# A change to a kernel

A Trainium2 kernel in raw Bass. Each change is traced through the code before it is run; then its result is given, and at the end why.

## The inputs

From the reference program:

~~~python
kernel_name = 'mk_decoder_postln_d1_seqx_r8_e7f242'
~~~

The reference program's inputs, by name, type and shape:

~~~text
x: float32 [32, 128, 128]
ctx_1024: float32 [32, 77, 128]
L0_attn_Wq: float32 [128, 128]
L0_attn_bq: float32 [128]
L0_attn_Wk: float32 [128, 128]
L0_attn_bk: float32 [128]
L0_attn_Wv: float32 [128, 128]
L0_attn_bv: float32 [128]
L0_attn_Wo: float32 [128, 128]
L0_attn_bo: float32 [128]
L0_xattn_W_Q: float32 [16, 128, 64]
L0_xattn_W_K: float32 [16, 128, 64]
L0_xattn_W_V: float32 [16, 128, 64]
L0_xattn_W_O: float32 [1024, 128]
L0_ffn_Wr: float32 [128, 8]
L0_ffn_W1: float32 [8, 128, 512]
L0_ffn_b1: float32 [8, 512]
L0_ffn_W2: float32 [8, 512, 128]
L0_ffn_b2: float32 [8, 128]
~~~

## The kernel

This version passes the check below. Parts that the changes do not touch are left out, as marked.

~~~python
from collections import namedtuple
from contextlib import ExitStack
import concourse.bass as bass
from concourse import mybir
ALU = mybir.AluOpType
ACT = mybir.ActivationFunctionType
AX = mybir.AxisListType
F32 = mybir.dt.float32
F32R = mybir.dt.float32r
BF16 = mybir.dt.bfloat16
I32 = mybir.dt.int32
P = 128
B = 32
PAIRS = B // 2
KEYS = 77
HEADS = 16
DK = 64
HK = HEADS * KEYS
CH = -(-HK // P)
HKP = CH * P
# ... lines 21 to 30 stand in the diff
ROW = P + E
RING_BANKS = 4
PHASES = 4
KEYS_MAIN = 64
KEYS_REST = KEYS - KEYS_MAIN
REST = 8 * KEYS_REST
# ... lines 37 to 88 left out
TOKENS = B * P
TOPK = max(4, -(-2 * TOKENS // E))
SB = TOPK // P
# ... lines 92 to 109 left out
def bank_of(at, name):
    return SLOT[at.first % PHASES][name] % RING_BANKS
# ... lines 112 to 114 left out
    bank = bank_of(at, name)
# ... lines 116 to 125 left out
def wait(eng, sem, count):
    if isinstance(count, int) and count <= 0:
        return
    eng.wait_ge(sem, count)
# ... lines 130 to 134 left out
    def at(p, first, nth, turn=None):
# ... lines 136 to 143 left out
def decoder_layer(nc, x, ctx_1024, ctx_rest, WqWkWo, Wv, bqkv, bo, W_Q, W_K, W_V, W_O, Wr, W1, b1, W2, b2, out):
    ctx = ExitStack()
    with ctx:
        def sb(name, shape, dt=F32):
            return ctx.enter_context(nc.sbuf_tensor(name, shape, dt))
        def sem(name):
            return ctx.enter_context(nc.semaphore(name))
        PS = ctx.enter_context(nc.psum_tensor("PS", [P, 8, 512], F32))
        ring = [PS[:, 3 + k, :] for k in range(RING_BANKS)]
        small = PS[:, 7, :]
        ident = sb("ident", [P, P])
# ... lines 155 to 157 left out
        brow = sb("brow", [1, P])
# ... lines 159 to 172 stand in the diff
            halves = [part(f"heads_{k}", [P, 2 * HEADS, P], F32R) for k in ("hi", "lo")]
# ... lines 174 to 209 stand in the diff
        landed = shared3[:, FC * TOPK:FC * TOPK + TOKENS].rearrange("p (b d) -> p b d", b=B)
        VO = [t.rearrange("p (e c d) -> p e c d", e=2, c=CH)
              for t in (VOeven[:, :], shared1[:, 0:2 * HKP])]
# ... lines 213 to 222 stand in the diff
        crcp = sb("crcp", [P, 2, HEADS])
# ... lines 224 to 229 left out
        gates = sb("gates", [P, B, E])
        gmax = sb("gmax", [P, B])
        gsum = sb("gsum", [P, B])
        grcp = sb("grcp", [P, B])
        gatesT = sb("gatesT", [P, 2 * P])
        above = sb("above", [P, 3, 2 * P], BF16)
        count = sb("count", [P, 2, 3 + 4], BF16)
        group = sb("group", [P, P], BF16)
        groupi = sb("groupi", [P, P], I32)
        passed = sb("passed", [P, 3 + 4])
        npassed = sb("npassed", [P, 1])
        nextpat = sb("nextpat", [P, 4], I32)
# ... lines 242 to 245 left out
        thr8 = sb("thr8", [E, E])
        thrb = sb("thrb", [P, E])
        before = sb("before", [P, P], BF16)
        beforef = sb("beforef", [P, P])
# ... lines 250 to 267 stand in the diff
        mvf = sb("mvf", [P, B, 2])
# ... lines 269 to 277 stand in the diff
        wv_in = sem("wv_in")
        small_in = sem("small_in")
        route_in = sem("route_in")
# ... lines 281 to 287 left out
        free = [sem(f"ring_free{k}") for k in range(RING_BANKS)]
# ... lines 289 to 333 left out
        w2_in = sem("w2_in")
# ... lines 335 to 341 stand in the diff
        group_done = sem("group_done")
# ... lines 343 to 356 left out
        idx_done = sem("idx_done")
        gathered = [[sem(f"gathered{b}_{h}") for h in range(SB)] for b in range(3)]
        xeT_full = sem("xeT_full")
        xeT_done = sem("xeT_done")
        hid_full = sem("hid_full")
        hid_done = sem("hid_done")
        ye_full = sem("ye_full")
        ye_added = sem("ye_added")
# ... lines 365 to 370 stand in the diff
        fin_full = sem("fin_full")
# ... lines 372 to 384 left out
        def ring_wait_full(eng, at, name):
            wait(eng, full[bank_of(at, name)], fills_before(at, name) + 1)
        def ring_wait_copied(eng, at, name):
            wait(eng, free[bank_of(at, name)], fills_before(at, name) + 1)
        def last_divided(eng, half, done):
            h, n = HEADS // 2 * half, HEADS // 2
            for at_pn, a, b in ((h * KEYS_MAIN, 0, KEYS_MAIN), (HEADS * KEYS_MAIN + h * KEYS_REST, KEYS_MAIN, KEYS)):
                eng.tensor_tensor(
                    pn[:, 1, at_pn:at_pn + n * (b - a)].rearrange("p (h k) -> p h k", h=n),
                    pc[:, 1, :].rearrange("p (h k) -> p h k", h=HEADS)[:, h:h + n, a:b],
# ... lines 395 to 402 stand in the diff
        FOLD = SETUP.index(("fold", 0))
# ... lines 404 to 448 left out
        def _(sp):
# ... lines 450 to 501 left out
            def step(at):
# ... lines 503 to 517 left out
                if runs("cross", first):
                    clear(p)
# ... lines 520 to 527 stand in the diff
                    store_rest(at, 1)
            sp.wait_ge(consts, 18)
            attention_steps(sp, step)
            sp.dma_start(w1[:, :, :], W1[:, 0:LISTED, :]).then_inc(w1_in, 16)
            sp.dma_start(w2[:, :, :, :], W2[:, 0:LISTED, :, :]).then_inc(w2_in, 16)
            sp.dma_start(b2b[:, :, :].rearrange("p e d -> p (e d)"),
                         b2.rearrange("(a e) d -> a (e d)", a=1).to_broadcast([P, E * P])).then_inc(b2b_in, 16)
# ... lines 535 to 547 left out
            for c in range(B // 4):
# ... lines 549 to 552 left out
                sp.dma_start(out[:, 4 * c:4 * c + 4, :],
# ... lines 554 to 567 stand in the diff
            pool.memset(ones[:, :], 1.0).then_inc(consts, 1)
            pool.wait_ge(consts, 1)
            pool.affine_select(out=ident[:, :], in_=ident[:, :], compare_op=ALU.not_equal, fill=1.0,
# ... lines 571 to 593 left out
            def step(at):
                p, first, nth, turn = at
# ... lines 596 to 601 stand in the diff
# ... lines 602 to 637 left out
                if prep:
                    wait(pool, var1, p + 2)
                    pool.tensor_tensor(rs1[:, :], ve1[:, :], mhalf[:, :], ALU.pow).then_inc(rstd1, 1)
# ... lines 641 to 644 left out
                elif cross:
# ... lines 646 to 660 stand in the diff
            def scatter(e):
# ... lines 662 to 680 stand in the diff
                                   mhalf[:, 0:1].to_broadcast([P, 4]), ALU.pow).then_inc(fin_rstd, 1)
        @block.scalar
        def _(act):
            act.dma_start(brow[:, 0:P], bo.rearrange("(a n) -> a n", a=1)).then_inc(small_in, 16)
            act.dma_start(bcol[:, :], bqkv).then_inc(small_in, 16)
            act.dma_start(wr[:, :], Wr).then_inc(route_in, 16)
# ... lines 687 to 700 left out
            def copy(at, name, dst, src):
                ring_wait_full(act, at, name)
                act.activation(dst, src, ACT.Copy).then_inc(free[bank_of(at, name)], 1)
            def step(at):
                p, first, nth, turn = at
                parity, phase = first % 2, first % PHASES
                def bank(name):
                    return ring[bank_of(at, name)]
# ... lines 709 to 812 left out
                if cross:
                    cross_pT(0)
# ... lines 815 to 821 stand in the diff
# ... lines 822 to 844 left out
            def copy_rows(e, h):
                act.wait_ge(xeT_full, 2 * e + h + 1)
                act.activation(xeT[:, 512 * h:512 * h + 512], PS[:, 3 + h, :], ACT.Copy).then_inc(xeT_done, 1)
            def gelu(k, h, c, bias):
# ... lines 849 to 882 stand in the diff
# ... lines 883 to 912 left out
            def link(i):
                links[0] += 1
                i.then_inc(chain, 1)
                dve.wait_ge(chain, links[0])
# ... lines 917 to 930 left out
            def step(at):
# ... lines 932 to 956 left out
                def last_shifted(k):
# ... lines 958 to 962 left out
                    dve.tensor_tensor(last_part(k, pc[:, 1, :]), s, cmax[:, 1, h].unsqueeze(2).to_broadcast([P, HEADS // 2, KEYS]),
                                      ALU.subtract).then_inc(last_sub, 1)
                def last_sums(k):
                    h = slice(HEADS // 2 * k, HEADS // 2 * (k + 1))
# ... lines 967 to 972 stand in the diff
                    dve.tensor_tensor(r2[:, e, :], ring[bank_of(at, name)][:, 0:P], x1[par][:, e, :],
                                      ALU.add).then_inc(free[bank_of(at, name)], 1)
                    ring_wait_copied(dve, at, name)
                    dve.bn_stats(st2[:, e, :], r2[:, e, :]).then_inc(ln2_steps, 1)
# ... lines 977 to 1003 left out
                def copy(name, dst, src):
                    ring_wait_full(dve, at, name)
                    dve.tensor_copy(dst, src).then_inc(free[bank_of(at, name)], 1)
# ... lines 1007 to 1076 left out
                if post:
# ... lines 1078 to 1083 stand in the diff
                if first == 0:
                    halves_of(at, ("VO first", 3), copy_half)
# ... lines 1086 to 1091 stand in the diff
                    dve.wait_ge(last_rcp, 2)
# ... lines 1093 to 1160 left out
            def make_idx(e):
                dve.wait_ge(list_full, e + 1)
# ... lines 1163 to 1179 stand in the diff
                dve.wait_ge(ye_full, 2 * e + h + 1)
                y = PS[:, 1 + h, :].rearrange("p (s d) -> p s d", d=P)
                dve.tensor_tensor(y, y, b2b[:, e:e + 1, :].to_broadcast([P, 4, P]), ALU.add).then_inc(ye_added, 1)
                dve.wait_ge(ye_added, 2 * e + h + 1)
                for s in range(4 * h, 4 * h + 4):
                    dve.wait_ge(gathered[e % 3][s], 16 * (e // 3 + 1))
                dve.tensor_tensor(ye[:, e % 2, 4 * h:4 * h + 4, :], y,
# ... lines 1187 to 1204 stand in the diff
                if e == 0 and first == 0:
                    dve.wait_ge(fin_x, 16)
                if added[0]:
                    dve.wait_ge(dense_added, added[0])
                for c in range(first, last):
                    dve.wait_ge(landed_in[c], 16 * (e + 1))
                    if e:
# ... lines 1212 to 1229 stand in the diff
                if e + 3 < LISTED:
                    make_idx(e + 3)
                if e >= 2:
                    add_landed(e - 2, 0, B // 8)
# ... lines 1234 to 1257 stand in the diff
                link(i)
                dve.tensor_scalar(vef[:, 4 * c:4 * c + 4], mvf[:, 4 * c:4 * c + 4, 1:2].rearrange("p b a -> p (b a)"), EPS,
# ... lines 1260 to 1268 stand in the diff
        def _(pe):
            pe.wait_ge(consts, 2)
            def keep_warm(n, bank=7):
                for _ in range(n):
# ... lines 1273 to 1278 stand in the diff
                    if SETUP_BANK[earlier] == SETUP_BANK[k]:
                        setup_wait_copied(pe, earlier)
                        break
                bank = PS[:, SETUP_BANK[k], :]
# ... lines 1283 to 1301 left out
            def step(at):
                p, first, nth, turn = at
                parity, phase = first % 2, first % PHASES
                def unit(name):
                    ring_wait_free(pe, at, name)
# ... lines 1307 to 1316 stand in the diff
                        name = ("A", h)
                        done(products(unit(name)[:, 0:4 * KEYS],
                                      ((MT[0][:, h, :], hi), (MT[0][:, h, :], lo), (MT[1][:, h, :], hi))), name)
                def values(name):
                    kind, u = name
                    hi, lo = [t[:, 0 if kind == "VO first" else values_pair(at), :] for t in cmain]
# ... lines 1323 to 1351 left out
                def cross_out(e, par):
                    name = ("AV2", e)
                    bank = unit(name)
                    for c in range(CH):
# ... lines 1356 to 1360 left out
                        i = pe.matmul(bank[:, 0:P], pT[0:rows, e, c * P:(c + 1) * P], VO[par][0:rows, e, c, :],
                                      start=(c == 0), stop=(c == CH - 1))
# ... lines 1363 to 1372 stand in the diff
                    wait(pe, self_free, 3 * (p + 1))
# ... lines 1374 to 1511 left out
            def fold_queries():
# ... lines 1513 to 1517 left out
                pe.matmul(small[:, P + 2:P + 3], wT[:, 0, :], bcol[:, 1:2], start=True, stop=True).then_inc(qk_full, 1)
            fold_queries()
            attention_steps(pe, step)
            for k in range(RING_BANKS):
# ... lines 1522 to 1554 stand in the diff
            for g in range(2):
# ... lines 1556 to 1562 stand in the diff
            for r in range(ROUNDS):
# ... lines 1564 to 1570 stand in the diff
                pe.wait_ge(taken_done, 1 if a == 0 else 2)
                t = taken[:, a:z, :, :].rearrange("p e a b -> p (e a b)")
# ... lines 1573 to 1590 left out
            def transpose_rows(e, h):
                if e:
                    pe.wait_ge(xeT_done, 2 * (e - 1) + h + 1)
                for s in range(4):
                    pe.wait_ge(gathered[e % 3][4 * h + s], 16 * (e // 3 + 1))
                    i = pe.transpose(PS[:, 3 + h, s * P:(s + 1) * P], xg[:, e % 3, 4 * h + s, 0:P], ident[:, :])
                i.then_inc(xeT_full, 1)
            def hidden(e, h):
                pe.wait_ge(xeT_done, 2 * e + h + 1)
                for c in range(FC):
                    k = hidden_before(e) + FC * h + c
                    pe.wait_ge(hid_done, k - len(HID_BANKS) + 1)
# ... lines 1603 to 1632 stand in the diff
            make_list(1)
            dense(FC * 2 * IN_ROUTING - done_so_far[0])
# ... lines 1635 to 1637 left out
            for e in range(LISTED):
                hidden(e, 0)
# ... lines 1640 to 1677 stand in the diff
# ... lines 1678 to 1714 left out
~~~

## The check

Each version is built for the chip and then run in the instruction-level simulator with its race detector on. The run must end, and the outputs must be finite and agree with the reference within bounds. A version can fail by a data race, a semaphore race, a deadlock, NaN or inf, wrong values, a read of memory that it has not written, or a refusal by the build. The simulator fills memory that was never written with NaN and refuses most reads of bytes that still belong to an earlier tile.

## Change 1, to the kernel above

~~~diff
--- before.py
+++ after.py
@@ -21,10 +21,13 @@
 E = 8
 F = 512
 FC = F // P
-LISTED = E - 1
-DENSE = E - 1
-GROUPS_OF_FOUR = B // 4
-IN_ROUTING = 6
+LISTED = E - 2
+DENSES = E - LISTED
+PARTS = DENSES * B // 4
+IN_ROUTING = 8
+BETWEEN = {1: IN_ROUTING, 3: IN_ROUTING + 1}
+AT_END = IN_ROUTING + len(BETWEEN)
+KEPT = 8
 EPS = 1e-5
 SELF_SCALE = -1.0 / 8.0
 CROSS_SCALE = 1.0 / 8.0
@@ -159,14 +162,20 @@
         bcol = sb("bcol", [P, 3])
         wqk = sb("wqk", [P, P])
         bqk = sb("bqk", [P, 2])
-        shared1 = sb("shared1", [P, 3 * SB * ROW])
-        xg = shared1[:, :].rearrange("p (b s n) -> p b s n", b=3, s=SB)
+        shared1 = sb("shared1", [P, 2 * HKP + DENSES * F])
+        xg = shared1[:, 0:3 * SB * ROW].rearrange("p (b s n) -> p b s n", b=3, s=SB)
+        w1d_raw = shared1[:, 2 * HKP:2 * HKP + DENSES * F].rearrange("p (d f) -> p d f", d=DENSES)
         with ExitStack() as set_up_only:
             won = set_up_only.enter_context(nc.sbuf_tensor("won", [P, HEADS // 2, P], F32))
             wheadsT = set_up_only.enter_context(nc.sbuf_tensor("wheadsT", [P, 3, HEADS // 2, P], F32))
-        xall = sb("xall", [P, B, P])
+        xall_hi = sb("xall_hi", [P, B, P], F32R)
         wT = sb("wT", [P, 3, P])
         wvo = sb("wvo", [P, 2, P + 1])
+        xall_lo = sb("xall_lo", [P, B, P], F32R)
+        xall = [xall_hi, xall_lo]
+        wr = sb("wr", [P, E])
+        wrs = [sb(f"wr_{k}", [P, E], F32R) for k in ("hi", "lo")]
+        b1T = sb("b1T", [P, E * FC])
         with ExitStack() as attention:
             def part(name, shape, dt=F32):
                 return attention.enter_context(nc.sbuf_tensor(name, shape, dt))
@@ -174,36 +183,36 @@
             cT = [part(f"cT_{k}", [P, 4 * KEYS], F32R) for k in ("hi", "lo")]
             cmain = [part(f"cmain_{k}", [P, 2, 2 * KEYS_MAIN], F32R) for k in ("hi", "lo")]
             VOeven = part("VOeven", [P, 2 * HKP])
+            xboth = [part(f"xboth{k}", [P, 2, 2, P]) for k in range(2)]
+            xin = [t[:, 0, :, :] for t in xboth]
+            xT = [t[:, 1, :, :] for t in xboth]
+            cin = part("cin", [P, 4 * KEYS])
+            crin = part("crin", [P, REST])
+            crest = [part(f"crest_{k}", [P, REST], F32R) for k in ("hi", "lo")]
+            stage = part("stage", [REST, 2, 4 * P])
+            xbo = part("xbo", [P, 2, P])
+            qT = part("qT", [P, 2, P])
+            vs = part("vs", [P, 2, P + 1])
+            skey = part("skey", [P, 2])
+            smin = part("smin", [P, 2])
+            pself = part("pself", [P, 2, P])
+            ssum = part("ssum", [P, 2])
+            srcp = part("srcp", [P, 2])
+            pselfT = part("pselfT", [P, 2, P])
+            st1 = part("st1", [P, 2, 6])
+            mv1 = part("mv1", [P, 2, 2])
+            ve1 = part("ve1", [P, 2])
+            rs1 = part("rs1", [P, 2])
+            x1 = [part(f"x1_{k}", [P, 2, P]) for k in range(2)]
+            x1T = part("x1T", [P, 2, P])
         MT = [t[:, 0:HEADS, :] for t in halves]
         NN = [t[:, HEADS:2 * HEADS, :] for t in halves]
         fin = sb("fin", [P, B, P])
         w1 = sb("w1", [P, LISTED, F])
         w2 = sb("w2", [P, LISTED, FC, P])
         b2b = sb("b2b", [P, E, P])
-        wr = sb("wr", [P, E])
-        b1T = sb("b1T", [P, E * FC])
-        xboth = [sb(f"xboth{k}", [P, 2, 2, P]) for k in range(2)]
-        xin = [t[:, 0, :, :] for t in xboth]
-        xT = [t[:, 1, :, :] for t in xboth]
-        cin = sb("cin", [P, 4 * KEYS])
-        crin = sb("crin", [P, REST])
-        crest = [sb(f"crest_{k}", [P, REST], F32R) for k in ("hi", "lo")]
-        stage = sb("stage", [REST, 2, 4 * P])
-        xbo = sb("xbo", [P, 2, P])
-        qT = sb("qT", [P, 2, P])
-        vs = sb("vs", [P, 2, P + 1])
-        skey = sb("skey", [P, 2])
-        smin = sb("smin", [P, 2])
-        pself = sb("pself", [P, 2, P])
-        ssum = sb("ssum", [P, 2])
-        srcp = sb("srcp", [P, 2])
-        pselfT = sb("pselfT", [P, 2, P])
-        st1 = sb("st1", [P, 2, 6])
-        mv1 = sb("mv1", [P, 2, 2])
-        ve1 = sb("ve1", [P, 2])
-        rs1 = sb("rs1", [P, 2])
-        x1 = [sb(f"x1_{k}", [P, 2, P]) for k in range(2)]
-        x1T = sb("x1T", [P, 2, P])
+        yd = sb("yd", [P, KEPT, 4 * P])
+        slot = sb("slot", [P, E, 2, B])
         shared3 = sb("shared3", [P, FC * TOPK + TOKENS])
         A = shared3[:, 0:6 * HK].rearrange("p (b n) -> p b n", b=6)
         hid = shared3[:, 0:FC * TOPK].rearrange("p (c t) -> p c t", c=FC)
@@ -213,10 +222,19 @@
         pc = sb("pc", [P, 2, HK])
         onehot = pc[:, :, :].rearrange("p e n -> p (e n)")[:, 0:B * P // 2].bitcast(BF16).rearrange(
             "p (b s) -> p b s", b=B)
+        pc_flat = pc[:, :, :].rearrange("p e n -> p (e n)")
+        hot8 = pc_flat[:, B * P // 2:B * P // 2 + B * SB // 2].bitcast(BF16).rearrange("p (b s) -> p b s", b=B)
+        tokens = pc_flat[:, B * P // 2 + B * SB // 2:B * P // 2 + 3 * B * SB // 2].bitcast(BF16).rearrange(
+            "p (b s a) -> p b s a", b=B, a=2)
         pn = sb("pn", [P, 2, HKP])
+        pn_flat = pn[:, :, :].rearrange("p e n -> p (e n)")
+        sloti, slotlo = [pn_flat[:, 2 * TOPK + E * B * k:2 * TOPK + E * B * (k + 1)].bitcast(I32).rearrange(
+            "p (e b) -> p e b", e=E) for k in range(2)]
         ye = pn[:, :, :].rearrange("p e n -> p (e n)")[:, 0:2 * TOPK].rearrange("p (b s d) -> p b s d", b=2, s=SB)
         pT = sb("pT", [P, 2, HKP])
         xeT = pT[:, 0, 0:TOPK]
+        totals = pT[:, 1, 0:2 * E * B]
+        slot2 = pT[:, 1, 2 * E * B:4 * E * B].rearrange("p (e a b) -> p e a b", e=E, a=2)
         first_rest = pT[0:REST, 1, 0:8 * P].rearrange("p (u n) -> p u n", u=2)
         cmax = sb("cmax", [P, 2, HEADS])
         csum = sb("csum", [P, 2, HEADS])
@@ -250,18 +268,11 @@
         onesb = sb("onesb", [P, P], BF16)
         keep = sb("keep", [P, E, 2 * B])
         taken = sb("taken", [P, E, 2, B], BF16)
-        totals = sb("totals", [P, 2 * E * B])
-        slot = sb("slot", [P, E, 2, B])
-        slot2 = sb("slot2", [P, E, 2, B])
-        sloti = sb("sloti", [P, E, B], I32)
-        slotlo = sb("slotlo", [P, E, B], I32)
         slothi = sb("slothi", [P, E, B], I32)
         iota = sb("iota", [P, P], I32)
         iotab = sb("iotab", [P, B], I32)
         iotap = sb("iotap", [P, 1], I32)
         pcol = sb("pcol", [P, 1])
-        hot8 = sb("hot8", [P, B, SB], BF16)
-        tokens = sb("tokens", [P, B, SB, 2], BF16)
         idx = sb("idx", [P, E, SB], I32)
         zeros = sb("zeros", [P, 2 * P])
         stf = sb("stf", [P, B, 6])
@@ -269,9 +280,9 @@
         vef = sb("vef", [P, B])
         rsf = sb("rsf", [P, B])
         nmf = sb("nmf", [P, B])
-        w1d = sb("w1d", [P, F])
-        w2d = sb("w2d", [P, FC, P])
-        weight = sb("weight", [P, B])
+        w1d = [sb(f"w1d_{k}", [P, DENSES, F], F32R) for k in ("hi", "lo")]
+        w2d = sb("w2d", [P, DENSES, FC, P])
+        weight = sb("weight", [P, DENSES, B])
         self_in = sem("self_in")
         heads_in = [sem(f"heads_in{k}") for k in range(3)]
         wo_in = sem("wo_in")
@@ -335,7 +346,11 @@
         g_sub = sem("g_sub")
         g_exp = sem("g_exp")
         gates_done = sem("gates_done")
-        wd_in = sem("wd_in")
+        w1d_in = sem("w1d_in")
+        w2d_in = sem("w2d_in")
+        w1d_split = sem("w1d_split")
+        wr_split = sem("wr_split")
+        x2T_hi = sem("x2T_hi")
         dense_full = sem("dense_full")
         dense_out = sem("dense_out")
         dense_added = sem("dense_added")
@@ -365,6 +380,8 @@
         ye_done = sem("ye_done")
         cleared = sem("cleared")
         scattered = [sem(f"scattered{k}") for k in range(2)]
+        last_added = sem("last_added")
+        last_bias_added = sem("last_bias_added")
         fin_x = sem("fin_x")
         landed_in = [sem(f"landed_in{c}") for c in range(B // 4)]
         landed_added = sem("landed_added")
@@ -395,8 +412,9 @@
                     crcp[:, 1, h:h + n].unsqueeze(2).to_broadcast([P, n, b - a]), ALU.mult).then_inc(done, 1)
         HID_BANKS = (5, 6)
         def hidden_before(e):
-            return FC * IN_ROUTING + 2 * FC * e + FC * sum(e > k for k in TAIL)
-        TAIL = {1: IN_ROUTING, 2: IN_ROUTING + 1}
+            return FC * IN_ROUTING + 2 * FC * e + FC * sum(e > k for k in BETWEEN)
+        def end_hidden(u):
+            return hidden_before(LISTED) + FC * (u - AT_END)
         CONSTS = 21
         SETUP = [("fold", 0)] + [("M", g) for g in range(4)] + [("N", g) for g in range(4)]
         SETUP_BANK = [0, 1, 2, 0, 1, 2, 0, 1, 2]
@@ -520,8 +538,8 @@
                 if runs("post", first):
                     store(p - 1, 1 - parity)
                 if first == PAIRS - 3:
-                    sp.dma_start(w1d[:, :], W1[:, DENSE, :]).then_inc(wd_in, 16)
-                    sp.dma_start(w2d[:, :, :], W2[:, DENSE, :, :]).then_inc(wd_in, 16)
+                    sp.dma_start(w1d_raw, W1[:, LISTED:E, :]).then_inc(w1d_in, 16)
+                    sp.dma_start(w2d[:, :, :, :], W2[:, LISTED:E, :, :]).then_inc(w2d_in, 16)
                 if runs("rest 1", first):
                     store_rest(at, 0)
                 if runs("rest 2", first):
@@ -554,14 +572,6 @@
                              fin[:, 4 * c:4 * c + 4, :]).then_inc(out_done, 16)
             sp.wait_ge(gates_stored, 16)
             sp.wait_ge(out_done, 16 * (B // 4))
-        def sum_of(b):
-            return PS[:, b // 4, b % 4 * P:(b % 4 + 1) * P]
-        def blocks_through(e, n):
-            return 2 * e + 1 + (n if e == LISTED - 1 else n // 4)
-        def y_bank(e, h, s):
-            if e == LISTED - 1:
-                return PS[:, (1, 2, 3, 4)[s], h * P:(h + 1) * P]
-            return PS[:, 1 + h, s * P:(s + 1) * P]
         @block.gpsimd
         def _(pool):
             pool.memset(ident[:, :], 0.0).then_inc(consts, 1)
@@ -596,6 +606,10 @@
                 parity = first % 2
                 prep, cross = runs("prep", first), runs("cross", first)
                 if first == -1:
+                    pool.wait_ge(route_in, 16 * 2)
+                    pool.tensor_copy(wrs[0][:, :], wr[:, :]).then_inc(wr_split, 1)
+                    pool.wait_ge(wr_split, 1)
+                    pool.tensor_tensor(wrs[1][:, :], wr[:, :], wrs[0][:, :].bitcast(F32), ALU.subtract).then_inc(wr_split, 1)
                     setup_wait_copied(pool, FOLD)
                     pool.wait_ge(qk_done, 3)
                 if prep:
@@ -646,15 +660,20 @@
                     divided(1)
                     second_power(p, 0)
             attention_steps(pool, step)
-            def gather(e, first=0, end=SB):
+            pool.wait_ge(w1d_in, 16)
+            pool.tensor_copy(w1d[0][:, :, :], w1d_raw).then_inc(w1d_split, 1)
+            pool.wait_ge(w1d_split, 1)
+            pool.tensor_tensor(w1d[1][:, :, :], w1d_raw, w1d[0][:, :, :].bitcast(F32), ALU.subtract).then_inc(w1d_split, 1)
+            def gather(e):
                 pool.wait_ge(idx_done, e + 1)
                 if e == 0:
+                    pool.wait_ge(w1d_split, 2)
                     pool.wait_ge(gates_stored, 16)
                     for k in range(2):
                         pool.wait_ge(stored[k], 16 * PAIRS // 2)
                 if e >= 3:
                     pool.wait_ge(ye_done, 2 * (e - 2))
-                for h in range(first, end):
+                for h in range(SB):
                     pool.indirect_dma_start(xg[:, e % 3, h, :], None, table,
                                             bass.IndirectOffsetOnAxis(ap=idx[:, e, h:h + 1], axis=0)
                                             ).then_inc(gathered[e % 3][h], 16)
@@ -662,19 +681,15 @@
                 if e == 0:
                     pool.wait_ge(cleared, 16 * LISTED * PAIRS)
                 for h in range(SB):
-                    pool.wait_ge(ye_done, blocks_through(e, h))
+                    pool.wait_ge(ye_done, 2 * e + 1 + h // (SB // 2))
                     pool.indirect_dma_start(spread[e], bass.IndirectOffsetOnAxis(ap=idx[:, e, h:h + 1], axis=0),
                                             ye[:, e % 2, h, :], None).then_inc(scattered[e % 2], 16)
             gather(0)
             gather(1)
             for e in range(LISTED):
-                if e + 2 < LISTED - 1:
+                if e + 2 < LISTED:
                     gather(e + 2)
-                elif e + 2 == LISTED - 1:
-                    gather(LISTED - 1, 0, SB - 2)
                 scatter(e)
-                if e + 2 == LISTED - 1:
-                    gather(LISTED - 1, SB - 2, SB)
             for c in range(B // 4):
                 pool.wait_ge(fin_var, c + 1)
                 pool.tensor_tensor(rsf[:, 4 * c:4 * c + 4], vef[:, 4 * c:4 * c + 4],
@@ -815,7 +830,9 @@
                 if first == PAIRS - 1:
                     last_weights(1)
                 if post:
-                    copy(at, "x2T", xall[:, bass.ds(2 * (p - 1), 2), :].rearrange("p e t -> p (e t)"), bank("x2T")[:, 0:2 * P])
+                    ring_wait_full(act, at, "x2T")
+                    act.activation(xall[0][:, bass.ds(2 * (p - 1), 2), :].rearrange("p e t -> p (e t)"), bank("x2T")[:, 0:2 * P],
+                                   ACT.Copy).then_inc(x2T_hi, 1)
                 if cross and first < PAIRS - 1:
                     cross_exp(1)
                 if heads:
@@ -849,34 +866,40 @@
                 act.wait_ge(hid_full, k + 1)
                 act.activation(hid[:, c, 512 * h:512 * h + 512], PS[:, HID_BANKS[k % len(HID_BANKS)], :], ACT.Gelu,
                                bias=b1T[:, bias:bias + 1]).then_inc(hid_done, 1)
-            def dense_copy(g, h):
-                act.wait_ge(dense_full, g + 1)
-                act.activation(xall[:, 4 * g:4 * g + 4, :].rearrange("p b d -> p (b d)"), PS[:, 1 + h, :],
-                               ACT.Copy).then_inc(dense_out, 1)
-            for g in range(IN_ROUTING + 1):
-                if g < IN_ROUTING:
-                    for c in range(FC):
-                        gelu(FC * g + c, g % 2, c, FC * DENSE + c)
-                if g:
-                    dense_copy(g - 1, (g - 1) % 2)
+            def dense_copy(u, h):
+                act.wait_ge(dense_full, u + 1)
+                if u >= KEPT:
+                    act.wait_ge(dense_added, u - KEPT + 1)
+                act.activation(yd[:, u % KEPT, :], PS[:, 1 + h, :], ACT.Copy).then_inc(dense_out, 1)
+            def dense_gelus(k, u, h):
+                for c in range(FC):
+                    gelu(k + c, h, c, FC * (LISTED + u % DENSES) + c)
+            for u in range(IN_ROUTING + 1):
+                if u < IN_ROUTING:
+                    dense_gelus(FC * u, u, u % 2)
+                if u:
+                    dense_copy(u - 1, (u - 1) % 2)
             for e in range(LISTED):
                 copy_rows(e, 0)
-                if 0 < e < LISTED - 1:
+                if e:
                     copy_rows(e, 1)
                 for n in range(2 * FC):
                     h, c = divmod(n, FC)
-                    if e in (0, LISTED - 1) and n == FC:
+                    if e == 0 and n == FC:
                         copy_rows(e, 1)
-                    if n == FC and e - 1 in TAIL:
-                        dense_copy(TAIL[e - 1], 1)
+                    if n == FC and e - 1 in BETWEEN:
+                        dense_copy(BETWEEN[e - 1], 1)
                     gelu(hidden_before(e) + n, h, c, FC * e + c)
-                if e in TAIL:
-                    for c in range(FC):
-                        gelu(hidden_before(e) + 2 * FC + c, 1, c, FC * DENSE + c)
+                if e in BETWEEN:
+                    dense_gelus(hidden_before(e) + 2 * FC, BETWEEN[e], 1)
+            for u in range(AT_END, PARTS):
+                dense_gelus(end_hidden(u), u, u % 2)
+                if u > AT_END:
+                    dense_copy(u - 1, (u - 1) % 2)
             for c in range(B // 4 - 1):
                 act.wait_ge(fin_shifted, c + 1)
                 for b in range(4 * c, 4 * c + 4):
-                    act.activation(fin[:, b, :], sum_of(b), ACT.Identity, bias=nmf[:, b:b + 1],
+                    act.activation(fin[:, b, :], fin[:, b, :], ACT.Identity, bias=nmf[:, b:b + 1],
                                    scale=rsf[:, b:b + 1]).then_inc(fin_done, 1)
         @block.vector
         def _(dve):
@@ -967,6 +990,13 @@
                     dve.wait_ge(last_exp, k + 1)
                     link(dve.tensor_reduce(csum[:, 1, h], last_part(k, pc[:, 1, :]), AX.X, ALU.add))
                     dve.reciprocal(crcp[:, 1, h], csum[:, 1, h]).then_inc(last_rcp, 1)
+                def x2T_rest():
+                    wait(dve, x2T_hi, p)
+                    ring_wait_full(dve, at, "x2T")
+                    two = bass.ds(2 * (p - 1), 2)
+                    dve.tensor_tensor(xall[1][:, two, :].rearrange("p e t -> p (e t)"), ring[bank_of(at, "x2T")][:, 0:2 * P],
+                                      xall[0][:, two, :].rearrange("p e t -> p (e t)").bitcast(F32),
+                                      ALU.subtract).then_inc(free[bank_of(at, "x2T")], 1)
                 def second_stats(q, e, par):
                     name = ("AV2", e)
                     ring_wait_full(dve, at, name)
@@ -1078,6 +1108,7 @@
                     second_norm(p - 1, 1, 1 - parity, nth - 1)
                 if first == PAIRS:
                     gates_shifted(1)
+                    x2T_rest()
                     gates_divided(1)
                 if cross and first < PAIRS - 1:
                     cross_sub(1)
@@ -1086,6 +1117,8 @@
                     halves_of(at, ("VO", 1), copy_half)
                 if prep:
                     first_norm()
+                if post and cross:
+                    x2T_rest()
                 if first == PAIRS - 1:
                     last_sums(0)
                     last_sums(1)
@@ -1163,17 +1196,6 @@
                 with nc.allow_low_precision(reason="numbers of tokens are whole and below 2 ** 24"):
                     dve.tensor_reduce(idx[:, e, :], PS[:, 7, 0:2 * SB].rearrange("p (s a) -> p s a", a=2), AX.X,
                                       ALU.add).then_inc(idx_done, 1)
-            def last_results():
-                e = LISTED - 1
-                dve.wait_ge(scattered[e % 2], 16 * SB * (e // 2))
-                for n in range(SB):
-                    dve.wait_ge(ye_full, blocks_through(e, n))
-                    y = y_bank(e, n // 4, n % 4)
-                    dve.tensor_tensor(y, y, b2b[:, e, :], ALU.add).then_inc(ye_added, 1)
-                    dve.wait_ge(ye_added, blocks_through(e, n))
-                    dve.wait_ge(gathered[e % 3][n], 16 * (e // 3 + 1))
-                    dve.tensor_scalar(ye[:, e % 2, n, :], y, xg[:, e % 3, n, P + e:P + e + 1], None,
-                                      ALU.mult).then_inc(ye_done, 1)
             def results(e, h):
                 if e >= 2:
                     dve.wait_ge(scattered[e % 2], 16 * SB * (e // 2))
@@ -1187,18 +1209,23 @@
                                   xg[:, e % 3, 4 * h:4 * h + 4, P + e:P + e + 1].to_broadcast([P, 4, P]),
                                   ALU.mult).then_inc(ye_done, 1)
             added = [0]
-            def dense_add(g, landed_before):
-                if g == 0:
+            landed_adds = [0]
+            def dense_add(u):
+                g, d = divmod(u, DENSES)
+                if u == 0:
                     dve.wait_ge(fin_x, 16)
                     dve.wait_ge(b2b_in, 16)
-                dve.wait_ge(dense_out, g + 1)
-                if landed_before:
-                    dve.wait_ge(landed_added, landed_before)
-                four = xall[:, 4 * g:4 * g + 4, :]
-                link(dve.tensor_tensor(four, four, b2b[:, DENSE:DENSE + 1, :].to_broadcast([P, 4, P]), ALU.add))
-                for b in range(4 * g, 4 * g + 4):
-                    i = dve.scalar_tensor_tensor(out=fin[:, b, :], in0=xall[:, b, :], scalar=weight[:, b:b + 1],
-                                                 in1=fin[:, b, :], op0=ALU.mult, op1=ALU.add)
+                dve.wait_ge(dense_out, u + 1)
+                if landed_adds[0]:
+                    dve.wait_ge(landed_added, landed_adds[0])
+                if u:
+                    dve.wait_ge(dense_added, u)
+                kept = yd[:, u % KEPT, :].rearrange("p (b d) -> p b d", d=P)
+                link(dve.tensor_tensor(kept, kept, b2b[:, LISTED + d:LISTED + d + 1, :].to_broadcast([P, 4, P]), ALU.add))
+                for b in range(4):
+                    i = dve.scalar_tensor_tensor(out=fin[:, 4 * g + b, :], in0=kept[:, b, :],
+                                                 scalar=weight[:, d, 4 * g + b:4 * g + b + 1],
+                                                 in1=fin[:, 4 * g + b, :], op0=ALU.mult, op1=ALU.add)
                 i.then_inc(dense_added, 1)
                 added[0] += 1
             def add_landed(e, first, last):
@@ -1212,18 +1239,19 @@
                         dve.wait_ge(landed_added, B // 4 * (e - 1) + c + 1)
                     dve.tensor_tensor(fin[:, 4 * c:4 * c + 4, :], fin[:, 4 * c:4 * c + 4, :],
                                       landed[:, 4 * c:4 * c + 4, :], ALU.add).then_inc(landed_added, 1)
+                    landed_adds[0] += 1
             take(0, 1)
             slots(0, 1)
             one_hots(0)
             take(1, E)
             make_idx(0)
             slots(1, E)
-            link(dve.scalar_tensor_tensor(out=weight[:, :], in0=sloti[:, DENSE, :], scalar=float(TOPK),
-                                          in1=g[:, DENSE, :], op0=ALU.is_lt, op1=ALU.mult))
+            link(dve.scalar_tensor_tensor(out=weight[:, :, :], in0=sloti[:, LISTED:E, :], scalar=float(TOPK),
+                                          in1=g[:, LISTED:E, :], op0=ALU.is_lt, op1=ALU.mult))
             for e in range(1, 3):
                 one_hots(e)
                 make_idx(e)
-            for e in range(LISTED - 1):
+            for e in range(LISTED):
                 if e + 3 < LISTED:
                     one_hots(e + 3)
                 results(e, 0)
@@ -1234,24 +1262,21 @@
                 results(e, 1)
                 if e >= 2:
                     add_landed(e - 2, B // 8, B // 4)
-                if e < 2:
-                    for k in range(IN_ROUTING // 2 * e, IN_ROUTING // 2 * (e + 1)):
-                        dense_add(k, 0)
-                if e - 1 in TAIL:
-                    dense_add(TAIL[e - 1], B // 4 * (e - 1))
-            add_landed(LISTED - 3, 0, B // 4)
-            last_results()
-            add_landed(LISTED - 2, 0, B // 4)
+                for u in ((0, 1, 2), (3, 4, 5), (6, 7), (8,), (), (9,))[e]:
+                    dense_add(u)
             def fin_shift(c):
                 dve.wait_ge(fin_rstd, c + 1)
                 dve.scalar_tensor_tensor(out=nmf[:, 4 * c:4 * c + 4],
                                          in0=mvf[:, 4 * c:4 * c + 4, 0:1].rearrange("p b a -> p (b a)"), scalar=-1.0,
                                          in1=rsf[:, 4 * c:4 * c + 4], op0=ALU.mult, op1=ALU.mult).then_inc(fin_shifted, 1)
-            dve.wait_ge(landed_added, B // 4 * (LISTED - 1))
-            for c in range(B // 4):
-                dve.wait_ge(fin_full, c + 1)
+            def fin_stats(c):
+                dve.wait_ge(landed_added, B // 4 * (LISTED - 1) + c + 1)
+                if c < B // 4 - 1:
+                    dve.wait_ge(dense_added, DENSES * (c + 1))
                 for b in range(4 * c, 4 * c + 4):
-                    i = dve.bn_stats(stf[:, b, :], sum_of(b))
+                    if c == B // 4 - 1:
+                        dve.wait_ge(last_added, b - 4 * c + 1)
+                    i = dve.bn_stats(stf[:, b, :], fin[:, b, :])
                 link(i)
                 for b in range(4 * c, 4 * c + 4):
                     i = dve.bn_aggr(mvf[:, b, :], stf[:, b, :])
@@ -1260,9 +1285,39 @@
                                   None, ALU.add).then_inc(fin_var, 1)
                 if c:
                     fin_shift(c - 1)
+            def last_bias():
+                dve.wait_ge(dense_added, PARTS - 1)
+                for b in range(B - 4, B):
+                    dve.scalar_tensor_tensor(out=fin[:, b, :], in0=b2b[:, E - 1, :], scalar=weight[:, DENSES - 1, b:b + 1],
+                                             in1=fin[:, b, :], op0=ALU.mult, op1=ALU.add).then_inc(last_bias_added, 1)
+            def last_add():
+                for s in range(4):
+                    b = B - 4 + s
+                    dve.wait_ge(dense_full, PARTS + s)
+                    dve.wait_ge(last_bias_added, s + 1)
+                    dve.scalar_tensor_tensor(out=fin[:, b, :], in0=PS[:, 1 + (PARTS - 1) % 2, s * P:(s + 1) * P],
+                                             scalar=weight[:, DENSES - 1, b:b + 1], in1=fin[:, b, :],
+                                             op0=ALU.mult, op1=ALU.add).then_inc(last_added, 1)
+            add_landed(LISTED - 2, 0, B // 4)
+            dense_add(10)
+            dense_add(11)
+            dense_add(12)
+            add_landed(LISTED - 1, 0, B // 4)
+            fin_stats(0)
+            fin_stats(1)
+            dense_add(13)
+            fin_stats(2)
+            fin_stats(3)
+            fin_stats(4)
+            fin_stats(5)
+            dense_add(14)
+            last_bias()
+            fin_stats(6)
+            last_add()
+            fin_stats(7)
             dve.wait_ge(fin_rstd, B // 4)
             for b in range(B - 4, B):
-                i = dve.tensor_scalar(fin[:, b, :], sum_of(b), mvf[:, b, 0:1], rsf[:, b:b + 1],
+                i = dve.tensor_scalar(fin[:, b, :], fin[:, b, :], mvf[:, b, 0:1], rsf[:, b:b + 1],
                                       ALU.subtract, ALU.mult)
             i.then_inc(fin_dve, 1)
         @block.tensor
@@ -1273,6 +1328,10 @@
                     pe.matmul(PS[:, bank, 0:P], ones[:, :], ones[:, :], start=True, stop=True)
             keep_warm(WARM)
             pe.wait_ge(consts, 4)
+            def products(bank, pairs):
+                for n, (a, b) in enumerate(pairs):
+                    i = pe.matmul(bank, a, b, start=(n == 0), stop=(n == len(pairs) - 1))
+                return i
             def set_up_unit(k):
                 kind, g = SETUP[k]
                 for earlier in range(k - 1, -1, -1):
@@ -1307,10 +1366,6 @@
                     return ring[bank_of(at, name)]
                 def done(i, name):
                     i.then_inc(full[bank_of(at, name)], 1)
-                def products(bank, pairs):
-                    for n, (a, b) in enumerate(pairs):
-                        i = pe.matmul(bank, a, b, start=(n == 0), stop=(n == len(pairs) - 1))
-                    return i
                 def heads(which):
                     hi, lo = [t[:, :] for t in cT]
                     for h in which:
@@ -1363,10 +1418,12 @@
                     done(i, name)
                 def router(a, z):
                     if a == 0:
+                        pe.wait_ge(wr_split, 2)
                         ring_wait_copied(pe, step_before(at), "x2T")
                         pe.wait_ge(self_free, 3 * PAIRS)
                     for b in range(a, z):
-                        i = pe.matmul(small[:, b * E:(b + 1) * E], xall[:, b, :], wr[:, :], start=True, stop=True)
+                        i = products(small[:, b * E:(b + 1) * E], ((xall[0][:, b, :], wrs[0][:, :]), (xall[0][:, b, :], wrs[1][:, :]),
+                                                                   (xall[1][:, b, :], wrs[0][:, :])))
                     if z in (16, B - 4, B):
                         i.then_inc(logits_full, 1)
                 def self_scores():
@@ -1522,33 +1579,35 @@
                 n = sum(runs(stage, q) for q in range(-2, PAIRS + 1) for j, (_, stage) in enumerate(UNITS[q % PHASES])
                         if j % RING_BANKS == k)
                 pe.wait_ge(free[k], n)
-            def dense_hidden(k, g, h, c):
+            def dense_hidden(k, u, c):
+                g, d = divmod(u, DENSES)
                 if k >= len(HID_BANKS):
                     pe.wait_ge(hid_done, k - len(HID_BANKS) + 1)
-                pe.matmul(PS[:, HID_BANKS[k % len(HID_BANKS)], :], w1d[:, c * P:(c + 1) * P],
-                          xall[:, 4 * g:4 * g + 4, :].rearrange("p b t -> p (b t)"), start=True, stop=True).then_inc(hid_full, 1)
-            def dense_result(k, g, h, s):
+                w_hi, w_lo = [t[:, d, c * P:(c + 1) * P] for t in w1d]
+                x_hi, x_lo = [t[:, 4 * g:4 * g + 4, :].rearrange("p b t -> p (b t)") for t in xall]
+                products(PS[:, HID_BANKS[k % len(HID_BANKS)], :],
+                         ((w_hi, x_hi), (w_lo, x_hi), (w_hi, x_lo))).then_inc(hid_full, 1)
+            def dense_result(k, u, h, s):
                 if s == 0:
-                    pe.wait_ge(hid_done, k)
-                    if g >= 2:
-                        pe.wait_ge(dense_out, g - 1)
+                    pe.wait_ge(hid_done, k + FC)
                 for c in range(FC):
                     i = pe.matmul(PS[:, 1 + h, s * P:(s + 1) * P], hid[:, c, 512 * h + s * P:512 * h + (s + 1) * P],
-                                  w2d[:, c, :], start=(c == 0), stop=(c == FC - 1))
-                if s == 3:
+                                  w2d[:, u % DENSES, c, :], start=(c == 0), stop=(c == FC - 1))
+                if s == 3 or u == PARTS - 1:
                     i.then_inc(dense_full, 1)
             done_so_far = [0]
             def dense(n):
                 for k in range(done_so_far[0], done_so_far[0] + n):
-                    g, j = divmod(k - FC, 2 * FC)
+                    u, j = divmod(k - FC, 2 * FC)
                     if k < FC:
-                        dense_hidden(k, 0, 0, k)
-                    elif g == IN_ROUTING - 1:
-                        dense_result(FC * (g + 1), g, g % 2, j)
-                    elif j % 2 == 0:
-                        dense_hidden(FC * (g + 1) + j // 2, g + 1, (g + 1) % 2, j // 2)
+                        dense_hidden(k, 0, k)
+                    elif u < IN_ROUTING - 1 and j % 2 == 0:
+                        dense_hidden(FC * (u + 1) + j // 2, u + 1, j // 2)
                     else:
-                        dense_result(FC * (g + 1), g, g % 2, j // 2)
+                        s = j if u == IN_ROUTING - 1 else j // 2
+                        if s == 0 and u >= 2:
+                            pe.wait_ge(dense_out, u - 1)
+                        dense_result(FC * u, u, u % 2, s)
                 done_so_far[0] += n
             pe.wait_ge(consts, CONSTS)
             pe.wait_ge(gates_done, 3)
@@ -1556,7 +1615,8 @@
                 i = pe.transpose(PS[:, 0, g * P:(g + 1) * P],
                                  gates[:, B // 2 * g:B // 2 * (g + 1), :].rearrange("p b e -> p (b e)"), ident[:, :])
             i.then_inc(gatesT_full, 1)
-            pe.wait_ge(wd_in, 16 * 2)
+            pe.wait_ge(w1d_split, 2)
+            pe.wait_ge(w2d_in, 16)
             dense(2)
             pe.wait_ge(group_done, 1)
             pe.wait_ge(columns_done, 1)
@@ -1564,7 +1624,7 @@
                 pe.wait_ge(counted, r + 1)
                 pe.matmul(PS[:, 0, 3 * P:3 * P + 7], group[:, :], count[:, r % 2, :], start=True, stop=True).then_inc(summed, 1)
                 if r < ROUNDS - 1:
-                    dense(2)
+                    dense(2 + r % 2)
             pe.wait_ge(thr8_done, 1)
             pe.matmul(PS[:, 0, 3 * P + 8:3 * P + 8 + E], ones[0:E, :], thr8[:, :], start=True, stop=True).then_inc(thrb_full, 1)
             def prefix(a, z):
@@ -1603,30 +1663,18 @@
                     pe.matmul(PS[:, HID_BANKS[k % len(HID_BANKS)], :], w1[:, e, c * P:(c + 1) * P], xeT[:, 512 * h:512 * h + 512],
                               start=True, stop=True).then_inc(hid_full, 1)
             def second_layer(e, h):
-                if e < LISTED - 1:
-                    pe.wait_ge(hid_done, hidden_before(e) + FC * (h + 1))
-                if e == LISTED - 1:
-                    pe.wait_ge(ye_done, 2 * e)
-                elif e:
+                pe.wait_ge(hid_done, hidden_before(e) + FC * (h + 1))
+                if e:
                     pe.wait_ge(ye_done, 2 * (e - 1) + h + 1)
-                if e == 0:
+                else:
                     pe.wait_ge(dense_out, IN_ROUTING - 1 + h)
-                if e - 1 in TAIL and h:
-                    pe.wait_ge(dense_out, TAIL[e - 1] + 1)
+                if e - 1 in BETWEEN and h:
+                    pe.wait_ge(dense_out, BETWEEN[e - 1] + 1)
                 for s in range(4):
-                    if e == LISTED - 1 and h:
-                        pe.wait_ge(ye_done, blocks_through(e, s))
-                    if e == LISTED - 1 and s == 2:
-                        pe.wait_ge(xeT_done, 2 * (e + 1))
                     for c in range(FC):
-                        if e == LISTED - 1 and s == 0:
-                            pe.wait_ge(hid_done, hidden_before(e) + FC * h + c + 1)
-                        i = pe.matmul(y_bank(e, h, s), hid[:, c, (4 * h + s) * P:(4 * h + s + 1) * P],
+                        i = pe.matmul(PS[:, 1 + h, s * P:(s + 1) * P], hid[:, c, (4 * h + s) * P:(4 * h + s + 1) * P],
                                       w2[:, e, c, :], start=(c == 0), stop=(c == FC - 1))
-                    if e == LISTED - 1:
-                        i.then_inc(ye_full, 1)
-                if e < LISTED - 1:
-                    i.then_inc(ye_full, 1)
+                i.then_inc(ye_full, 1)
             make_list(0)
             prefix(1, E)
             dense(7)
@@ -1640,38 +1688,33 @@
                 if e == 0:
                     transpose_rows(0, 1)
                     make_list(2)
-                if e - 1 in TAIL:
+                if e - 1 in BETWEEN:
                     pe.wait_ge(ye_done, 2 * e)
                     for s in range(4):
-                        dense_result(hidden_before(e), TAIL[e - 1], 1, s)
-                if e < LISTED - 1:
-                    hidden(e, 1)
-                    second_layer(e, 0)
-                else:
-                    transpose_rows(e, 1)
-                    second_layer(e, 0)
-                    hidden(e, 1)
+                        dense_result(hidden_before(e) - FC, BETWEEN[e - 1], 1, s)
+                hidden(e, 1)
+                second_layer(e, 0)
                 if e + 1 < LISTED:
                     transpose_rows(e + 1, 0)
-                if e + 1 < LISTED - 1:
                     transpose_rows(e + 1, 1)
+                else:
+                    for c in range(FC):
+                        dense_hidden(end_hidden(AT_END) + c, AT_END, c)
                 if e + 3 < LISTED:
                     make_list(e + 3)
                 second_layer(e, 1)
-                if e in TAIL:
+                if e in BETWEEN:
                     for c in range(FC):
-                        dense_hidden(hidden_before(e) + 2 * FC + c, TAIL[e], 1, c)
-            pe.wait_ge(hid_done, hidden_before(LISTED - 1) + 2 * FC)
-            pe.wait_ge(idx_done, LISTED)
-            pe.wait_ge(ye_done, blocks_through(LISTED - 1, SB - 1))
-            for c in range(B // 4):
-                pe.wait_ge(landed_added, B // 4 * (LISTED - 2) + c + 1)
-                pe.matmul(PS[:, c, :], ident[:, :], fin[:, 4 * c:4 * c + 4, :].rearrange("p b d -> p (b d)"),
-                          start=True, stop=False)
-            for c in range(B // 4):
-                pe.wait_ge(landed_in[c], 16 * LISTED)
-                pe.matmul(PS[:, c, :], ident[:, :], landed[:, 4 * c:4 * c + 4, :].rearrange("p b d -> p (b d)"),
-                          start=False, stop=True).then_inc(fin_full, 1)
+                        dense_hidden(hidden_before(e) + 2 * FC + c, BETWEEN[e], c)
+            for u in range(AT_END, PARTS):
+                if u < AT_END + 2:
+                    pe.wait_ge(ye_done, 2 * (LISTED - 1) + u % 2 + 1)
+                else:
+                    pe.wait_ge(dense_out, u - 1)
+                for n in range(FC):
+                    if u + 1 < PARTS:
+                        dense_hidden(end_hidden(u + 1) + n, u + 1, n)
+                    dense_result(end_hidden(u), u, u % 2, n)
 def laid_out(inputs):
     import numpy as _np
     a = {name: _np.asarray(value) for name, value in inputs.items()}
~~~

### Trace

1. Hunks in order.
 - Constants: LISTED 7→6, DENSES 2, PARTS 16, IN_ROUTING 8, BETWEEN {1:8, 3:9}, AT_END 10, KEPT 8.
 - SBUF: `shared1` resized with `w1d_raw` inside it; `xall` and `wr` become F32R hi/lo pairs.
 - SBUF: the small attention tensors move from `sb` to `part`; new `yd`; `slot` moved.
 - SBUF: `hot8`, `tokens`, `sloti`, `slotlo`, `totals`, `slot2` become views of pc, pn and pT; `w2d` and `weight` doubled; `w1d` becomes an F32R hi/lo pair, each twice the old size.
 - Semaphores: w1d_in, w2d_in, w1d_split, wr_split, x2T_hi, last_added, last_bias_added.
 - `hidden_before`, `end_hidden`; sp loads of the dense weights; three helper functions removed.
 - pool: two splits, whole gathers. act: x2T hi copy, dense copies into `yd`, end loop, normalisation from `fin`.
 - dve: `x2T_rest`, `last_results` removed, dense adds, `fin_stats`, `last_bias`, `last_add`.
 - pe: `products` hoisted, router of three products, dense units, end loop on banks 1, 2, 5, 6.

2. Views. TOKENS = 4096, TOPK = 1024, SB = 8. `tokens` ends at 2048 + 128 + 256 = 2432 floats, and pc has 2·1232 = 2464. `slotlo` ends at 2048 + 512 = 2560, and pn has 2·1280 = 2560. `slot2` ends at 1024 inside pT[:, 1], which has 1280. `xg` needs 3·8·136 = 3264 floats and `shared1` has 2560 + 1024 = 3584. All are in bounds. `xg` overlaps `w1d_raw`; gather 0 has `pool.wait_ge(w1d_split, 2)`, which closes that overlap.

3. x2T. ACT reads the ring bank and increments `x2T_hi`; DVE waits `wait(dve, x2T_hi, p)`. At step p the pair is p-1, so ACT has made p increments when it is done. The two readers of the bank are ordered, and only DVE increments `free`. PE therefore refills after both. The writer of `xall[0]` precedes the subtraction through the same wait.

4. Set-up overlay. `won` 4096 + `wheadsT` 12288 = 16384 bytes per partition, and `xall_hi` is 32·128·4 = 16384. `wT` therefore starts exactly behind the scope that was closed. This shows that what is allocated after a closed scope takes over its bytes, and that the layout relies on it.

5. Attention overlay, in bytes per partition from the start of the scope:
 - halves 32768; cT 2464 → 35232; cmain 2048 → 37280; VOeven 10240 → 47520.
 - xboth 4096 → 51616; cin 1232 → 52848; crin 416 → 53264; crest 832 → 54096; stage 4096 → 58192.
 - xbo 1024 → 59216; qT 1024 → 60240; vs 1032 → 61272; skey and smin 16 → 61288; pself 1024 → 62312; ssum and srcp 16 → 62328; pselfT 1024 → 63352.
 - st1 48, mv1 16, ve1 8, rs1 8 → 63432; x1 2048 → 65480; x1T 1024 → 66504.

 After the scope: fin 16384; w1 12288 → 28672; w2 12288 → 40960; b2b 4096 → 45056; yd 16384 → 61440; slot 2048 → 63488. Then `shared3` starts at 63488.

6. Does `shared3` fall on live bytes? x1_0 is [63432, 64456), x1_1 is [64456, 65480), x1T is [65480, 66504). All but the first 56 bytes lie inside `shared3`. Its first 754 floats are also `A = shared3[:, 0:6 * HK]`, in buffer 0 (1232 floats). A is attention data: the unit `("A", h)` is computed in `step`, in the same steps in which `r2 = ... x1[par]` is formed and x1T feeds the cross attention. The old layout had 47520 bytes of parts below 49152 bytes of fin, w1, w2 and b2b, so `shared3` cleared them. The copies into A are in left-out lines. Nothing printed orders them against x1, since under the old layout they were separate memory.

7. Hidden counters. dense() issues 64 items: k = 0..3 hidden 0, then pairs, then k = 60..63 as results of u = 7 with s = 0..3. Result u waits `hid_done, k + FC` = 4u + 4. `hidden_before(6)` = 32 + 48 + 8 = 88 = `end_hidden(10)`. The BETWEEN unit at e = 1 uses 48..51, and its result at e = 2 passes `hidden_before(2) - FC` = 52 - 4 = 48. The counts agree.

8. Order of the end loop. u = 10: PE issues hidden 11 beside result 10. u = 12 waits dense_out 11, for which ACT has to do gelus 11 and copy 10; both are fed by u = 10. u = 15 waits dense_out 14, from copy 13, after gelus 14 fed by u = 13. `yd` slot reuse at copy 14 waits dense_added 7, long met. There is no cycle. Gelu 12 overwrites hid half 0 only after hidden 12, which PE issues behind result 10; the Trainium skill ("TensorE: Matmul & The Clock Gate") states that matmuls complete in program order.

9. The last unit. For u = 15 every block increments `dense_full`: `if s == 3 or u == PARTS - 1`. All four blocks go to bank 1 + 15 % 2 = 2, columns 128s to 128s+127. DVE block 0 waits `dense_full, PARTS + s` = 16 and reads `PS[:, 2, 0:P]`. PE goes on to s = 1, 2, 3 in bank 2 with no wait for DVE. Does `dense_add(14)` order them? It waits for dense_out 15, which is copy 14, behind gelus 15 only; result 15 on PE is not behind that. So read s = 0 and write s = 1 in one bank and quadrant are unordered. The Trainium skill (page "PSUM — Partial Sum Buffer") says that this pairing collides even on disjoint columns and asks for guards by bank. The removed code spread the blocks over banks 1 to 4 and waited `ye_done` before the second use of each.

10. Final sums. `fin_stats(7)` waits landed_added 48 = 8·6 and last_added up to 4. `last_bias` waits dense_added 15, and `last_add` waits last_bias_added s+1. The counts match. `scalar_tensor_tensor` there takes one tensor from PSUM, so it is legal.

11. Weighing. Two faults of the same kind stand. The first met is the overlap of A buffer 0 with x1 and x1T during attention, which recurs on many pairs. The second is the bank 2 read against later PE writes at the tail. The overlap might also show as wrong values, but the race detector should report the unordered accesses first. The forecast is a data race.

Verdict before the run: it fails with a data race (chance of passing: 6 in 100).

### Result

The version read memory that it had not written, or went out of bounds.

~~~text
RuntimeError: Attempt to read data for sbuf tensor shared3 (id: 61) accessed memory that's potentially conflicting with
  - pselfT (line 181, 
~~~

## Trying a fix

Steps 5 and 6 found the short overlay but summed unpadded sizes, so `pselfT` seemed to end at 63352, clear of `shared3`. The message, cut after `pselfT`, contradicts that. Rounded up to 32 bytes, cT gains 32, `cin` 16, `vs` 24, and `skey`, `smin`, `ssum`, `srcp` 24 each: 168 in all. `pselfT` ends at 63520, past the 63488 where `shared3` starts; `x1T` ends at 66752. The move of the small tensors into `part` set it off: `A`, still live, likely loses bytes to them. One repair puts at least 3264 bytes of late-written memory before `shared3`. The `w1d` pair has 8192, with printed writers, and costs no space; its Pool write needs a wait for the end of attention. Step 9's separate bank 2 fault is mended too.

~~~diff
--- before.py
+++ after.py
@@ -214,4 +214,5 @@
         yd = sb("yd", [P, KEPT, 4 * P])
         slot = sb("slot", [P, E, 2, B])
+        w1d = [sb(f"w1d_{k}", [P, DENSES, F], F32R) for k in ("hi", "lo")]
         shared3 = sb("shared3", [P, FC * TOPK + TOKENS])
         A = shared3[:, 0:6 * HK].rearrange("p (b n) -> p b n", b=6)
@@ -281,5 +282,4 @@
         rsf = sb("rsf", [P, B])
         nmf = sb("nmf", [P, B])
-        w1d = [sb(f"w1d_{k}", [P, DENSES, F], F32R) for k in ("hi", "lo")]
         w2d = sb("w2d", [P, DENSES, FC, P])
         weight = sb("weight", [P, DENSES, B])
@@ -661,4 +661,5 @@
                     second_power(p, 0)
             attention_steps(pool, step)
+            pool.wait_ge(gates_done, 3)
             pool.wait_ge(w1d_in, 16)
             pool.tensor_copy(w1d[0][:, :, :], w1d_raw).then_inc(w1d_split, 1)
@@ -1296,5 +1297,5 @@
                     dve.wait_ge(dense_full, PARTS + s)
                     dve.wait_ge(last_bias_added, s + 1)
-                    dve.scalar_tensor_tensor(out=fin[:, b, :], in0=PS[:, 1 + (PARTS - 1) % 2, s * P:(s + 1) * P],
+                    dve.scalar_tensor_tensor(out=fin[:, b, :], in0=PS[:, (2, 3, 4, 7)[s], s * P:(s + 1) * P],
                                              scalar=weight[:, DENSES - 1, b:b + 1], in1=fin[:, b, :],
                                              op0=ALU.mult, op1=ALU.add).then_inc(last_added, 1)
@@ -1592,5 +1593,6 @@
                     pe.wait_ge(hid_done, k + FC)
                 for c in range(FC):
-                    i = pe.matmul(PS[:, 1 + h, s * P:(s + 1) * P], hid[:, c, 512 * h + s * P:512 * h + (s + 1) * P],
+                    i = pe.matmul(PS[:, (2, 3, 4, 7)[s] if u == PARTS - 1 else 1 + h, s * P:(s + 1) * P],
+                                  hid[:, c, 512 * h + s * P:512 * h + (s + 1) * P],
                                   w2d[:, u % DENSES, c, :], start=(c == 0), stop=(c == FC - 1))
                 if s == 3 or u == PARTS - 1:
~~~

With the `w1d` pair moved, `shared3` starts at 71680, past the padded end 66752, and the total does not grow. `gates_done` at 3 follows the last router products, hence the reads of `x1` and `x1T`. Banks 3, 4 and 7 are free by then through `xeT_done` and the gathers behind `idx_done`. The risks are a left-out use of moved memory, such as `stage` under `yd`, or another fault hidden so far. Passing is more likely than not. Chance of passing: 66 in 100.

The patched version passed the check.

The run confirms the repair as a whole; the patched version was not run on a chip. It cures the overlap. No run tested the wait or the bank hunks alone. "`gates_done` at 3 follows the last router products" rests partly on left-out lines. The wait gives up any overlap of the Pool split with the last gates, and whether it was needed is not shown. The last four blocks keep their order, in banks 2, 3, 4 and 7.

## Why change 1 failed

The rule that decides the case is the check's own: most reads of bytes that still belong to an earlier tile are refused. Step 4 showed its ground: what is allocated after a closed scope takes over its bytes. A later tensor may do so if it is first used when the scope's tensors there are done.

`shared3` is not such a tensor, since its view `A` is attention data. The instruction that read is not named; a read of `A` buffer 0 is likely, but the lines that write and read `A` are left out. Before the change, fin, w1, w2 and b2b took 49152 bytes, more than the attention parts, so `shared3` began past them.

A chip would be harmed too, by the code's own layout: `A` and the tail of `pselfT`, `x1` and `x1T` are attention data in the same bytes, and writes to one destroy the other (not run).

The trace in hindsight. Step 11 chose the wrong kind of failure: "the race detector should report the unordered accesses first". The check's own text names the refusal of bytes of an earlier tile, and the order of the two checkers was assumed.

Step 5 packed the sizes without rounding. Step 6's "first 56 bytes" of x1_0 outside `shared3` falls with it: with 32-byte rounding, which is inferred because it fits the message, x1_0 starts at 63680, wholly inside, and the 754 floats become 816.

Step 9's fault on bank 2 stands by the code. The failing run stopped at the overlap, and the patched version already spreads the blocks over four banks, so no run shows whether the check would have reported it.

To carry over. When tensors move into a scope whose bytes are reused, sum both sides with the allocator's rounding and check that every later tensor used during that scope's life shares no bytes with a tensor of the scope that is still in use or will be used again. Starting past the end of the scope is one way to ensure this. File such an overlap under the checker's rule on bytes of an earlier tile as well as under a data race.
